# A change to a kernel

A Trainium2 kernel in Tile for eight cores. Each change is traced through the code before it is run; then its result is given, and at the end why.

## The inputs

From the reference program:

~~~python
kernel_name = 'mk_prb_d2_jaxref_r4_d173a2'
~~~

The reference program's inputs, by name, type and shape, before any split over the cores:

~~~text
L0_attn_x: bfloat16 [8, 512, 256]
L0_attn_Wqkv: bfloat16 [16, 256, 48]
L0_attn_bqkv: bfloat16 [16, 48]
L0_attn_Wout: bfloat16 [256, 256]
L0_attn_bout: bfloat16 [256]
L0_ffn_gate_w: bfloat16 [8, 256]
L0_ffn_gate_b: bfloat16 [8]
L0_ffn_w1: bfloat16 [8, 256, 352]
L0_ffn_b1: bfloat16 [8, 352]
L0_ffn_w3: bfloat16 [8, 256, 352]
L0_ffn_b3: bfloat16 [8, 352]
L0_ffn_w2: bfloat16 [8, 352, 256]
L0_ffn_b2: bfloat16 [8, 256]
L0_ffn_sw1: bfloat16 [256, 352]
L0_ffn_sb1: bfloat16 [352]
L0_ffn_sw3: bfloat16 [256, 352]
L0_ffn_sb3: bfloat16 [352]
L0_ffn_sw2: bfloat16 [352, 256]
L0_ffn_sb2: bfloat16 [256]
L1_attn_Wz: bfloat16 [4, 256, 64]
L1_attn_bz: bfloat16 [4, 64]
L1_attn_Wh: bfloat16 [4, 256, 64]
L1_attn_bh: bfloat16 [4, 64]
L1_attn_Wg: bfloat16 [256, 256]
L1_attn_bg: bfloat16 [256]
L1_ffn_gate: bfloat16 [8, 256]
L1_ffn_corr_bias: bfloat16 [8]
L1_ffn_w1: bfloat16 [8, 128, 128]
L1_ffn_w2: bfloat16 [8, 128, 128]
L1_ffn_fc1_w: bfloat16 [128, 256]
L1_ffn_fc2_w: bfloat16 [256, 128]
L1_ffn_up_w: bfloat16 [1024, 256]
L1_ffn_down_w: bfloat16 [256, 1024]
~~~

## The kernel

This version passes the check below.

~~~python
import concourse.bass as bass
import concourse.tile as tile
from concourse import mybir
from concourse.masks import make_identity
BF = mybir.dt.bfloat16
F16 = mybir.dt.float16
F32 = mybir.dt.float32
ACT = mybir.ActivationFunctionType
ALU = mybir.AluOpType
AX = mybir.AxisListType
H0 = 352
NCH = 25
def input_shard_spec():
    return {"L0_attn_x": (("core_a", "core_b", "hbm"), None, None)}
def kernel(tc: tile.TileContext, ins: dict, outs: list) -> None:
    nc = tc.nc
    out = outs[0]
    ins = {k: v[:] for k, v in ins.items()}
    nosync = mybir.DependencyInfo(mybir.DependencyClass.NoSync, mybir.DependencyReason.DATA)
    def bc(ap, shape):
        return ap.to_broadcast(shape)
    with (
        tc.sbuf_pool(name="const", bufs=1) as cp,
        tc.sbuf_pool(name="work", bufs=1) as wp,
        tc.psum_pool(name="psS", bufs=4) as psS,
        tc.psum_pool(name="psU", bufs=2) as psU,
        tc.psum_pool(name="psV", bufs=2) as psV,
        tc.sbuf_pool(name="l0", bufs=1) as p0,
    ):
        attcm = tc.sbuf_pool(name="att", bufs=1)
        pa = attcm.__enter__()
        cur = [pa]
        def ptS(shape, dt=F32):
            return psS.tile(shape, dt, tag="S", name="S")
        def ptX(shape, dt=F32):
            return psU.tile(shape, dt, tag="U", name="U")
        def ptV(shape, dt=F32):
            return psV.tile(shape, dt, tag="V", name="V")
        xs = cp.tile([128, 4, 256], BF, name="xs")
        xsrc = ins["L0_attn_x"].rearrange("o (t p) d -> p (o t) d", p=128)
        for t in range(0, 4, 2):
            nc.sync.dma_start(out=xs[:, t:t + 2, :], in_=xsrc[:, t:t + 2, :])
        def flat(n, c=128):
            a = ins[n].flatten() if len(ins[n].shape) > 1 else ins[n]
            return a.rearrange("(r c) -> r c", c=c)
        prowA = cp.tile([40, 128], BF, name="prowA")
        bq = ins["L0_attn_bqkv"].rearrange("(g i) e -> g i e", i=4)
        prow3 = prowA.rearrange("p (i e) -> p i e", i=4)
        q2 = nc.scalar
        q2.dma_start(out=prow3[0:4], in_=bq[:, :, 0:32])
        q2.dma_start(out=prow3[4:8], in_=bq[:, :, 16:48])
        q2.dma_start(out=prowA[8:24, :], in_=flat("L0_ffn_gate_w"))
        q2.dma_start(out=prowA[24:40, :], in_=flat("L1_ffn_gate"))
        wqkv = pa.tile([128, 2, 16, 48], BF, name="wqkv")
        for k in range(2):
            nc.sync.dma_start(
                out=wqkv[:, k],
                in_=ins["L0_attn_Wqkv"][:, k * 128:(k + 1) * 128, :].rearrange("h p e -> p h e"),
            )
        bvrow = cp.tile([1, 16, 16], BF, name="bvrow")
        nc.sync.dma_start(out=bvrow[:], in_=ins["L0_attn_bqkv"][:, 32:48].rearrange("(o h) e -> o h e", o=1))
        prow = cp.tile([64, 128], BF, name="prow")
        nc.vector.memset(prow[:], 0.0)
        q2 = nc.sync
        for nm, r0 in (("1", 0), ("3", 25)):
            q2.dma_start(out=prow[r0:r0 + 22, :], in_=flat("L0_ffn_b" + nm))
            q2.dma_start(out=prow[r0 + 22:r0 + 24, :], in_=ins["L0_ffn_sb" + nm][0:256].rearrange("(r c) -> r c", c=128))
            q2.dma_start(out=prow[r0 + 24:r0 + 25, 0:96], in_=ins["L0_ffn_sb" + nm][256:352].rearrange("(r c) -> r c", c=96))
        gb0 = cp.tile([128, 8], BF, name="gb0")
        q2.dma_start(out=gb0[:], in_=ins["L0_ffn_gate_b"].partition_broadcast(128))
        w1s = p0.tile([128, 2, 9 * H0], BF, name="w1s")
        w3s = p0.tile([128, 2, 9 * H0], BF, name="w3s")
        w2s = p0.tile([128, NCH, 256], BF, name="w2s")
        for (dst, nm) in ((w3s, "L0_ffn_sw3"), (w1s, "L0_ffn_sw1")):
            nc.sync.dma_start(out=dst[:, :, 8 * H0:9 * H0], in_=ins[nm].rearrange("(k p) h -> p k h", p=128))
        def load_up(e0, n=2):
            for (dst, nm) in ((w3s, "L0_ffn_w3"), (w1s, "L0_ffn_w1")):
                for k in range(2):
                    nc.sync.dma_start(
                        out=dst[:, k, e0 * H0:(e0 + n) * H0].rearrange("p (e h) -> p e h", e=n),
                        in_=ins[nm][e0:e0 + n, k * 128:(k + 1) * 128, :].rearrange("e p h -> p e h"),
                    )
        load_up(0)
        l1w2 = pa.tile([128, 8, 128], BF, name="l1w2")
        nc.sync.dma_start(out=l1w2[:], in_=ins["L1_ffn_w2"].rearrange("e p c -> p e c"))
        for e0 in (2, 4, 6):
            load_up(e0)
        upT = cp.tile([128, 2, 1024], BF, name="upT")
        dnT = cp.tile([128, 8, 256], BF, name="dnT")
        w1T = cp.tile([128, 8, 128], BF, name="w1T")
        fcT = cp.tile([128, 4, 128], BF, name="fcT")
        wouts = p0.tile([128, 2, 256], BF, name="wouts")
        nc.sync.dma_start(out=wouts[:], in_=ins["L0_attn_Wout"].rearrange("(k p) d -> p k d", p=128))
        nc.sync.dma_start(out=w2s[:, 22:24, :], in_=ins["L0_ffn_sw2"][0:256, :].rearrange("(c p) d -> p c d", p=128))
        nc.sync.dma_start(out=w2s[0:96, 24, :], in_=ins["L0_ffn_sw2"][256:352, :])
        w2f = ins["L0_ffn_w2"].rearrange("e h d -> (e h) d").rearrange("(c p) d -> p c d", p=128)
        nc.sync.dma_start(out=w2s[:, 0:11, :], in_=w2f[:, 0:11, :])
        nc.sync.dma_start(out=w2s[:, 11:22, :], in_=w2f[:, 11:22, :])
        nc.sync.dma_start_transpose(out=upT[:], in_=ins["L1_ffn_up_w"])
        nc.sync.dma_start_transpose(out=dnT[:], in_=ins["L1_ffn_down_w"])
        nc.sync.dma_start_transpose(out=w1T[:].rearrange("p e c -> p (e c)"), in_=ins["L1_ffn_w1"].rearrange("e p c -> (e p) c"))
        nc.sync.dma_start_transpose(out=fcT[:, 0:2, :], in_=ins["L1_ffn_fc1_w"])
        nc.sync.dma_start_transpose(out=fcT[:, 2:4, :].rearrange("p a b -> p (a b)"), in_=ins["L1_ffn_fc2_w"])
        b2c = cp.tile([10, 256], BF, name="b2c")
        q2.dma_start(out=b2c[0:8, :], in_=ins["L0_ffn_b2"][:, :])
        q2.dma_start(out=b2c[8:9, :], in_=ins["L0_ffn_sb2"].rearrange("(r c) -> r c", r=1))
        q2.dma_start(out=b2c[9:10, :], in_=ins["L0_attn_bout"].rearrange("(r c) -> r c", r=1))
        prow1 = cp.tile([6, 128], BF, name="prow1")
        q2.dma_start(out=prow1[0:2, :], in_=flat("L1_attn_bz"))
        q2.dma_start(out=prow1[2:4, :], in_=flat("L1_attn_bh"))
        q2.dma_start(out=prow1[4:6, :], in_=flat("L1_attn_bg"))
        gb1 = cp.tile([128, 8], BF, name="gb1")
        q2.dma_start(out=gb1[:], in_=ins["L1_ffn_corr_bias"].partition_broadcast(128))
        wz = cp.tile([128, 2, 4, 64], BF, name="wz")
        wh = cp.tile([128, 2, 4, 64], BF, name="wh")
        for k in range(2):
            nc.sync.dma_start(out=wz[:, k], in_=ins["L1_attn_Wz"][:, k * 128:(k + 1) * 128, :].rearrange("n p c -> p n c"))
            nc.sync.dma_start(out=wh[:, k], in_=ins["L1_attn_Wh"][:, k * 128:(k + 1) * 128, :].rearrange("n p c -> p n c"))
        wg = cp.tile([128, 2, 256], BF, name="wg")
        nc.sync.dma_start(out=wg[:], in_=ins["L1_attn_Wg"].rearrange("(k p) d -> p k d", p=128))
        half = cp.tile([128, 4], F32, name="half")
        nc.gpsimd.memset(half[:], -0.5)
        idf = cp.tile([128, 128], F32, name="idf")
        make_identity(nc, idf[:])
        idh = cp.tile([128, 128], F16, name="idh")
        nc.gpsimd.tensor_copy(idh[:], idf[:])
        idb = cp.tile([128, 128], BF, name="idb")
        nc.gpsimd.tensor_copy(idb[:], idf[:])
        iot = cp.tile([128, 8], F32, name="iot")
        nc.gpsimd.iota(iot[:], pattern=[[-1, 8]], base=8, channel_multiplier=0, allow_small_or_imprecise_dtypes=True)
        onesr = cp.tile([1, 128], BF, name="onesr")
        nc.gpsimd.memset(onesr[:], 1.0)
        vaug = pa.tile([128, 4, 16, 17], BF, name="vaug")
        nc.gpsimd.memset(vaug[:, :, :, 16:17], 1.0)
        rwT = cp.tile([10, 512], F16, name="rwT")
        nc.gpsimd.memset(rwT[:], 1.0)
        sel = cp.tile([8, 8, 128], F16, name="sel")
        nc.gpsimd.memset(sel[:], 1.0)
        nc.gpsimd.affine_select(out=sel[:], in_=sel[:], pattern=[[-1, 8], [0, 128]], compare_op=ALU.is_equal, fill=0.0, base=0, channel_multiplier=1)
        def small(nm, shape, dt=F32):
            return wp.tile(list(shape), dt, name=nm)
        def layernorm_T(src, t0, nt, xnT, lo, pfx):
            st = small(pfx + "st", (128, nt, 6))
            mv = small(pfx + "mv", (128, nt, 2))
            ve = small(pfx + "ve", (128, nt))
            rs = small(pfx + "rs", (128, nt))
            xh = cur[0].tile([128, nt, 256], F16, name=pfx + "xh")
            xl = cur[0].tile([128, nt, 256], F16, name=pfx + "xl")
            for t in range(nt):
                nc.vector.bn_stats(st[:, t, :], src[:, t, :])
                nc.vector.bn_aggr(mv[:, t, :], st[:, t, :])
            nc.vector.tensor_scalar(out=ve[:], in0=mv[:, :, 1], scalar1=1e-5, scalar2=None, op0=ALU.add)
            nc.gpsimd.tensor_tensor(out=rs[:], in0=ve[:], in1=half[:, 0:nt], op=ALU.pow)
            for t in range(nt):
                nc.vector.tensor_scalar(out=xh[:, t, :], in0=src[:, t, :], scalar1=mv[:, t, 0:1], scalar2=rs[:, t:t + 1], op0=ALU.subtract, op1=ALU.mult)
            for u in range(0, nt, 2):
                pt = ptS([128, 2, 256], F16)
                for t in range(2):
                    for k in range(2):
                        nc.tensor.transpose(pt[:, k, t * 128:(t + 1) * 128], xh[:, u + t, k * 128:(k + 1) * 128], idh[:])
                s = slice((t0 + u) * 128, (t0 + u + 2) * 128)
                nc.scalar.activation(xnT[:, 0, s], pt[:, 0, :], ACT.Copy)
                nc.vector.tensor_copy(xnT[:, 1, s], pt[:, 1, :])
            for u in range(0, nt, 2):
                xf = cur[0].tile([128, 2, 256], F32, name=pfx + "xf", bufs=2)
                for t in range(2):
                    nc.vector.tensor_scalar(out=xf[:, t, :], in0=src[:, u + t, :], scalar1=mv[:, u + t, 0:1], scalar2=rs[:, u + t:u + t + 1], op0=ALU.subtract, op1=ALU.mult)
                nc.gpsimd.tensor_tensor(out=xl[:, u:u + 2, :], in0=xf[:], in1=xh[:, u:u + 2, :], op=ALU.subtract)
            s = slice(t0 * 128, (t0 + nt) * 128)
            pt = ptX([128, 2, nt * 128], F16)
            for t in range(nt):
                for k in range(2):
                    nc.tensor.transpose(pt[:, k, t * 128:(t + 1) * 128], xl[:, t, k * 128:(k + 1) * 128], idh[:])
            nc.vector.tensor_copy(lo[:, :, s], pt[:])
        def router_logits(xnT, lo, t0, nt, gT):
            lp = ptX([128, nt, 8])
            for t in range(nt):
                n = 0
                for src in (xnT, lo):
                    for k in range(2):
                        nc.tensor.matmul(lp[:, t, :], lhsT=src[:, k, (t0 + t) * 128:(t0 + t + 1) * 128], rhs=gT[:, k::2], start=(n == 0), stop=(n == 3))
                        n += 1
            return lp
        def top2(v, nt, pfx):
            sh = [128, nt, 8]
            cur = v
            ohs = []
            for i in range(2):
                m = small(f"{pfx}m{i}", (128, nt))
                nc.vector.tensor_reduce(out=m[:], in_=cur[:], axis=AX.X, op=ALU.max)
                eq = small(f"{pfx}eq{i}", sh)
                nc.vector.tensor_tensor(out=eq[:], in0=cur[:], in1=bc(m[:].unsqueeze(2), sh), op=ALU.is_equal)
                tt = small(f"{pfx}t{i}", sh)
                nc.vector.tensor_tensor(out=tt[:], in0=eq[:], in1=bc(iot[:].unsqueeze(1), sh), op=ALU.mult)
                mm = small(f"{pfx}mm{i}", (128, nt))
                nc.vector.tensor_reduce(out=mm[:], in_=tt[:], axis=AX.X, op=ALU.max)
                oh = small(f"{pfx}oh{i}", sh)
                nc.vector.tensor_tensor(out=oh[:], in0=tt[:], in1=bc(mm[:].unsqueeze(2), sh), op=ALU.is_equal)
                ohs.append(oh)
                if i == 0:
                    v2 = small(f"{pfx}v2", sh)
                    nc.vector.scalar_tensor_tensor(out=v2[:], in0=oh[:], scalar=-1e30, in1=cur[:], op0=ALU.mult, op1=ALU.add)
                    cur = v2
            msk = small(f"{pfx}msk", sh)
            nc.vector.tensor_tensor(out=msk[:], in0=ohs[0][:], in1=ohs[1][:], op=ALU.add)
            return msk
        def weights_T(w, dst, nt):
            tp = ptX([8, nt * 128], F16)
            for t in range(nt):
                nc.tensor.transpose(tp[:, t * 128:(t + 1) * 128], w[:, t, :], idh[:])
            nc.vector.tensor_copy(dst, tp[:])
        wu = ptX([128, 512])
        for i in range(14):
            nc.tensor.matmul(wu[:, 0:128], lhsT=idb[:], rhs=idb[:], start=True, stop=True)
        xnT = cp.tile([128, 2, 512], F16, name="xnT")
        xlo = pa.tile([128, 2, 512], F16, name="xlo")
        layernorm_T(xs, 0, 4, xnT, xlo, "a")
        pp = ptX([128, 40], BF)
        nc.tensor.transpose(pp[:], prowA[:], idb[0:40, 0:40])
        pcA = cp.tile([128, 8], F32, name="pcA")
        nc.scalar.activation(pcA[:], pp[:, 0:8], ACT.Copy)
        gTs = cp.tile([128, 32], BF, name="gTs")
        nc.scalar.activation(gTs[:], pp[:, 8:40], ACT.Copy)
        wqk = pa.tile([128, 2, 2, 16, 32], BF, name="wqk")
        for k in range(2):
            nc.vector.tensor_copy(wqk[:, k, 0], wqkv[:, k, :, 0:32])
            nc.vector.tensor_copy(wqk[:, k, 1], wqkv[:, k, :, 16:48])
        qT = pa.tile([128, 4, 512], BF, name="qT")
        kT = pa.tile([128, 4, 512], BF, name="kT")
        for g in range(4):
            qk = [ptS([128, 512]), ptS([128, 512])]
            for j in range(2):
                for k in range(2):
                    nc.tensor.matmul(qk[j][:], lhsT=wqk[:, k, j, 4 * g:4 * g + 4, :], rhs=xnT[:, k, :], start=(k == 0), stop=(k == 1))
            nc.vector.tensor_scalar(out=qT[:, g, :], in0=qk[0][:], scalar1=pcA[:, g:g + 1], scalar2=None, op0=ALU.add)
            nc.scalar.activation(kT[:, g, :], qk[1][:], ACT.Identity, bias=pcA[:, 4 + g:5 + g])
        for tp in range(2):
            vp = ptX([128, 2, 256])
            for t2 in range(2):
                t = tp * 2 + t2
                for k in range(2):
                    nc.tensor.matmul(vp[:, t2, :], lhsT=xnT[:, k, t * 128:(t + 1) * 128], rhs=wqkv[:, k, :, 32:48], start=(k == 0), stop=False)
                nc.tensor.matmul(vp[:, t2, :], lhsT=onesr[:], rhs=bvrow[:], start=False, stop=True)
            nc.vector.tensor_copy(vaug[:, 2 * tp:2 * tp + 2, :, 0:16], vp[:].rearrange("p t (h e) -> p t h e", e=16))
        y = cp.tile([128, 4, 256], BF, name="y")
        exps = []
        ls = cp.tile([128, 4, 4, 4], F32, name="ls")
        def sc_mm(S, off, g, i, j):
            w = 512 - 128 * j
            nc.tensor.matmul(
                S[:, off:off + w],
                lhsT=kT[32 * i:32 * i + 16, g, 128 * j:128 * (j + 1)],
                rhs=qT[32 * i:32 * i + 16, g, 128 * j:512],
                start=True, stop=True, tile_position=(32 * i, 0),
            )
        def do_exp(S, nm, step):
            P = pa.tile([128, 512], BF, tag="pt", name=nm, bufs=22)
            exps.append(nc.scalar.activation(P[:], S[:], ACT.Exp, scale=0.25))
            v = P[:].rearrange("p (q c) -> p q c", c=128)[:, 0::step, :]
            nc.gpsimd.affine_select(out=v, in_=v, pattern=[[0, -(-4 // step)], [1, 128]], compare_op=ALU.is_ge, fill=0.0, base=0, channel_multiplier=-1)
            return P
        pp = ptX([128, 64], BF)
        nc.tensor.transpose(pp[:], prow[:], idb[0:64, 0:64])
        pc = cp.tile([128, 64], F32, name="pc")
        nc.vector.tensor_copy(pc[:], pp[:])
        silus = []
        order = [22, 23, 24] + list(range(22))
        slot = {}
        pairs = [[22, 23], [24]] + [[c, c + 1] for c in range(0, 22, 2)]
        for pi, grp in enumerate(pairs):
            for b, c in enumerate(grp):
                slot[c] = (pi, b)
        g_all = p0.tile([128, NCH, 512], F16, name="g_all")
        def csize(c):
            return 96 if c == 24 else 128
        uts = {}
        def up_chunk(c, early):
            pi, b = slot[c]
            if pi not in uts:
                uts[pi] = p0.tile([128, 2, 512], F32, name="ut", bufs=6)
            ut = uts[pi]
            M = csize(c)
            h3 = wp.tile([128, 512], F32, name="h3", bufs=2)
            pt = ptX if early else ptS
            hb, ha = pt([128, 512]), pt([128, 512])
            for (h, ws) in ((hb, w3s), (ha, w1s)):
                for k in range(2):
                    nc.tensor.matmul(h[:M], lhsT=ws[:, k, 128 * c:128 * c + M], rhs=xnT[:, k, :], start=(k == 0), stop=(k == 1))
            if early:
                nc.vector.tensor_scalar(out=h3[:M, :], in0=hb[:M], scalar1=pc[:M, 25 + c:26 + c], scalar2=None, op0=ALU.add)
            else:
                nc.scalar.activation(h3[:M, :], hb[:M], ACT.Identity, bias=pc[:M, 25 + c:26 + c])
            nc.vector.scalar_tensor_tensor(out=ut[:M, b, :], in0=ha[:M], scalar=pc[:M, c:c + 1], in1=h3[:M, :], op0=ALU.add, op1=ALU.mult)
        def silu_pair(pi):
            ut = uts[pi]
            grp = pairs[pi]
            M = csize(grp[0])
            n = len(grp)
            if grp[0] >= 22:
                si = nc.scalar.activation(g_all[:M, grp[0]:grp[0] + n, :], ut[:M, 0:n, :], ACT.Silu)
            else:
                si = nc.scalar.activation(ut[:M, 0:n, :], ut[:M, 0:n, :], ACT.Silu)
                for b, c in enumerate(grp):
                    eng = nc.gpsimd if b == 1 else nc.vector
                    eng.tensor_tensor(out=g_all[:, c, :], in0=ut[:, b, :], in1=rwb[:, chunk_rw[c], :], op=ALU.mult)
            silus.append(si)
            tc.add_manual_dep(si.ins, exps[-1].ins.name, nosync, reason="act tables")
        def route():
            sh4 = [128, 4, 8]
            lp = router_logits(xnT, xlo, 0, 4, gTs[:, 0:16])
            rm = small("rm", (128, 4))
            nc.vector.tensor_reduce(out=rm[:], in_=lp[:], axis=AX.X, op=ALU.max)
            rl = small("rl", sh4)
            nc.vector.tensor_tensor(out=rl[:], in0=lp[:], in1=bc(rm[:].unsqueeze(2), sh4), op=ALU.subtract)
            re = small("re", sh4)
            exps.append(nc.scalar.activation(re[:], rl[:], ACT.Exp))
            rsum = small("rsum", (128, 4))
            nc.vector.tensor_reduce(out=rsum[:], in_=re[:], axis=AX.X, op=ALU.add)
            nc.vector.reciprocal(rsum[:], rsum[:])
            sc = small("sc", sh4)
            nc.vector.tensor_tensor(out=sc[:], in0=re[:], in1=bc(rsum[:].unsqueeze(2), sh4), op=ALU.mult)
            bs = small("bs", sh4)
            nc.vector.tensor_tensor(out=bs[:], in0=sc[:], in1=bc(gb0[:].unsqueeze(1), sh4), op=ALU.add)
            msk = top2(bs, 4, "r0")
            rw0 = small("rw0", sh4, dt=F16)
            nc.vector.tensor_tensor(out=rw0[:], in0=sc[:], in1=msk[:], op=ALU.mult)
            weights_T(rw0, rwT[0:8, :], 4)
            rwd = nc.dram_tensor("rw_scratch", [8, 512], F16)
            nc.sync.dma_start(out=rwd[:, :], in_=rwT[0:8, :])
            rwb = p0.tile([128, 14, 512], F16, name="rwb")
            nc.sync.dma_start(out=rwb[:, 0:8, :], in_=rwd[:, :].partition_broadcast(128))
            chunk_rw = {}
            nmix = 8
            for c in range(22):
                ea, eb = (128 * c) // H0, (128 * c + 127) // H0
                if ea == eb:
                    chunk_rw[c] = ea
                else:
                    pb = eb * H0 - 128 * c
                    nc.sync.dma_start(out=rwb[0:pb, nmix, :], in_=rwd[ea, :].partition_broadcast(pb))
                    nc.sync.dma_start(out=rwb[pb:128, nmix, :], in_=rwd[eb, :].partition_broadcast(128 - pb))
                    chunk_rw[c] = nmix
                    nmix += 1
            return rwb, chunk_rw
        EARLY = {1: [22], 2: [23], 3: [24], 5: [0], 6: [1], 7: [2], 8: [3]}
        step = [0]
        def fill():
            n = step[0]
            step[0] += 1
            for c in EARLY.get(n, ()):
                up_chunk(c, True)
        for G in range(2):
            blk = {}
            for gg in range(2):
                g = 2 * G + gg
                Ss = [ptS([128, 512]) for _ in range(4)]
                for i in range(4):
                    sc_mm(Ss[i], 0, g, i, 0)
                for i in range(4):
                    blk[(g, i, 0)] = (do_exp(Ss[i], f"p0_{g}{i}", 4), 0)
                if g == 0:
                    rwb, chunk_rw = route()
                fill()
                Ss = [ptS([128, 512]) for _ in range(4)]
                for j, off in ((1, 0), (3, 384)):
                    for i in range(4):
                        sc_mm(Ss[i], off, g, i, j)
                for i in range(4):
                    P = do_exp(Ss[i], f"p1_{g}{i}", 3)
                    blk[(g, i, 1)] = (P, 0)
                    blk[(g, i, 3)] = (P, 384)
                fill()
            Ss = [ptS([128, 512]) for _ in range(4)]
            for gg in range(2):
                for i in range(4):
                    sc_mm(Ss[i], 256 * gg, 2 * G + gg, i, 2)
            for i in range(4):
                P = do_exp(Ss[i], f"p2_{G}{i}", 2)
                for gg in range(2):
                    blk[(2 * G + gg, i, 2)] = (P, 256 * gg)
            fill()
            for gg in range(2):
                g = 2 * G + gg
                pv = ptV([128, 4, 4, 17])
                for i in range(4):
                    for t in range(4):
                        for j in range(t + 1):
                            P, off = blk[(g, i, j)]
                            o = off + (t - j) * 128
                            nc.tensor.matmul(pv[:, t, i, :], lhsT=P[:, o:o + 128], rhs=vaug[:, j, 4 * g + i, :], start=(j == 0), stop=(j == t))
                nc.vector.reciprocal(ls[:, g], pv[:, :, :, 16])
                for t in range(4):
                    nc.vector.tensor_tensor(
                        out=y[:, t, 64 * g:64 * g + 64].rearrange("p (h e) -> p h e", e=16),
                        in0=pv[:, t, :, 0:16], in1=bc(ls[:, g, t, :].unsqueeze(2), [128, 4, 16]), op=ALU.mult)
        x1 = cp.tile([128, 4, 256], F32, name="x1")
        accs = [None, None]
        def down_start(h):
            accs[h] = ptV([128, 2, 256])
            for t2 in range(2):
                t = 2 * h + t2
                nc.tensor.matmul(accs[h][:, t2, :], lhsT=rwT[:, t * 128:(t + 1) * 128], rhs=b2c[:], start=(t2 == 0), stop=False, skip_group_check=True)
        def down_pair(h, pi):
            for c in pairs[pi]:
                M = csize(c)
                for t2 in range(2):
                    t = 2 * h + t2
                    nc.tensor.matmul(accs[h][:, t2, :], lhsT=g_all[:M, c, t * 128:(t + 1) * 128], rhs=w2s[:M, c, :], start=False, stop=False, skip_group_check=True)
        def down_end(h):
            for t2 in range(2):
                t = 2 * h + t2
                for k in range(2):
                    nc.tensor.matmul(accs[h][:, t2, :], lhsT=yT[:, k, t * 128:(t + 1) * 128], rhs=wouts[:, k, :], start=False, stop=(k == 1), skip_group_check=True)
            for t2 in range(2):
                t = 2 * h + t2
                nc.vector.tensor_tensor(out=x1[:, t, :], in0=accs[h][:, t2, :], in1=xs[:, t, :], op=ALU.add)
        down_start(0)
        late = [c for c in order if not any(c in v for v in EARLY.values())]
        todo = 0
        for pi in range(len(pairs)):
            silu_pair(pi)
            for c in late[2 * pi:2 * pi + 2]:
                up_chunk(c, False)
            if pi >= 4:
                down_pair(0, todo)
                todo += 1
        while todo < len(pairs):
            down_pair(0, todo)
            todo += 1
        pre = small("pre", (1, 1))
        pi_ = nc.scalar.activation(pre[:], half[0:1, 0:1], ACT.Sigmoid)
        tc.add_manual_dep(pi_.ins, silus[-1].ins.name, nosync, reason="act tables")
        yT = p0.tile([128, 2, 512], BF, name="yT")
        yp = ptX([128, 2, 512], BF)
        for t in range(4):
            for k in range(2):
                nc.tensor.transpose(yp[:, k, t * 128:(t + 1) * 128], y[:, t, k * 128:(k + 1) * 128], idb[:])
        nc.vector.tensor_copy(yT[:], yp[:])
        cE = cp.tile([128, 8, 256], BF, name="cE")
        for e0 in range(0, 8, 2):
            cpz = ptX([128, 2, 256])
            for e in range(2):
                nc.tensor.matmul(cpz[:, e, :], lhsT=l1w2[:, e0 + e, :], rhs=fcT[:, 2:4, :].rearrange("p a b -> p (a b)"), start=True, stop=True)
            nc.vector.tensor_copy(cE[:, e0:e0 + 2, :], cpz[:])
        pp = ptX([128, 6], BF)
        nc.tensor.transpose(pp[:], prow1[:], idb[0:6, 0:6])
        pc1 = cp.tile([128, 6], F32, name="pc1")
        nc.vector.tensor_copy(pc1[:], pp[:])
        attcm.__exit__(None, None, None)
        l1cm = tc.sbuf_pool(name="l1", bufs=1, reuse_waits="tile")
        p1 = l1cm.__enter__()
        cur[0] = p1
        xnT1 = p1.tile([128, 2, 512], F16, name="xnT1")
        xlo1 = p1.tile([128, 2, 512], F16, name="xlo1")
        hT = p1.tile([128, 2, 512], F16, name="hT")
        mine = p1.tile([128, 4, 256], BF, name="mine")
        every = p1.tile([128, 2, 8, 512], BF, name="every")
        sh2 = [128, 2, 8]
        def ln1(h):
            layernorm_T(x1[:, 2 * h:2 * h + 2, :], 2 * h, 2, xnT1, xlo1, "b")
        def mix(h):
            tk = slice(256 * h, 256 * h + 256)
            lp = router_logits(xnT1, xlo1, 2 * h, 2, gTs[:, 16:32])
            zh = [ptS([128, 2, 256]), ptS([128, 2, 256])]
            for n, (ws, c) in enumerate(((wz, 0), (wz, 1), (wh, 0), (wh, 1))):
                for k in range(2):
                    nc.tensor.matmul(zh[n // 2][:, n % 2, :], lhsT=ws[:, k, 2 * c:2 * c + 2, :], rhs=xnT1[:, k, tk], start=(k == 0), stop=(k == 1))
            s1 = small("s1", sh2)
            nc.scalar.activation(s1[:], lp[:], ACT.Sigmoid)
            za = p1.tile([128, 2, 256], F32, name="za", bufs=1)
            zz = p1.tile([128, 2, 256], F32, name="zz", bufs=2)
            bb = p1.tile([128, 2, 256], F32, name="bb", bufs=2)
            for c in range(2):
                nc.scalar.activation(zz[:, c, :], zh[0][:, c, :], ACT.Sigmoid, bias=pc1[:, c:c + 1])
            sf = small("sf", sh2)
            nc.vector.tensor_tensor(out=sf[:], in0=s1[:], in1=bc(gb1[:].unsqueeze(1), sh2), op=ALU.add)
            v5 = sf[:].rearrange("p t (g a b) -> p (t g) a b", g=2, a=2)
            hi = small("hi", (128, 4, 2))
            lw = small("lw", (128, 4, 2))
            nc.vector.tensor_tensor(out=hi[:], in0=v5[:, :, :, 0], in1=v5[:, :, :, 1], op=ALU.max)
            nc.vector.tensor_tensor(out=lw[:], in0=v5[:, :, :, 0], in1=v5[:, :, :, 1], op=ALU.min)
            t1 = small("t1", (128, 4))
            t2_ = small("t2_", (128, 4))
            t3 = small("t3", (128, 4))
            nc.vector.tensor_tensor(out=t1[:], in0=hi[:, :, 0], in1=hi[:, :, 1], op=ALU.max)
            nc.vector.tensor_tensor(out=t2_[:], in0=hi[:, :, 0], in1=hi[:, :, 1], op=ALU.min)
            nc.vector.tensor_tensor(out=t3[:], in0=lw[:, :, 0], in1=lw[:, :, 1], op=ALU.max)
            nc.vector.tensor_tensor(out=t2_[:], in0=t2_[:], in1=t3[:], op=ALU.max)
            gs = small("gs", (128, 2, 2))
            nc.vector.tensor_tensor(out=gs[:].rearrange("p t g -> p (t g)"), in0=t1[:], in1=t2_[:], op=ALU.add)
            gm = small("gm", (128, 2, 2))
            nc.vector.tensor_tensor(out=gm[:, :, 0], in0=gs[:, :, 0], in1=gs[:, :, 1], op=ALU.is_ge)
            nc.vector.tensor_tensor(out=gm[:, :, 1], in0=gs[:, :, 0], in1=gs[:, :, 1], op=ALU.is_lt)
            sm = small("sm", sh2)
            nc.vector.tensor_tensor(out=sm[:].rearrange("p t (g a) -> p (t g) a", g=2), in0=sf[:].rearrange("p t (g a) -> p (t g) a", g=2),
                                    in1=bc(gm[:].rearrange("p t g -> p (t g)").unsqueeze(2), [128, 4, 4]), op=ALU.mult)
            msk = top2(sm, 2, "r1")
            wr = small("wr", sh2)
            nc.vector.tensor_tensor(out=wr[:], in0=s1[:], in1=msk[:], op=ALU.mult)
            wsum = small("wsum", (128, 2))
            nc.vector.tensor_reduce(out=wsum[:], in_=wr[:], axis=AX.X, op=ALU.add)
            nc.vector.tensor_scalar(out=wsum[:], in0=wsum[:], scalar1=1e-20, scalar2=None, op0=ALU.add)
            nc.vector.reciprocal(wsum[:], wsum[:])
            wn = small("wn", sh2, dt=F16)
            nc.vector.tensor_tensor(out=wn[:], in0=wr[:], in1=bc(wsum[:].unsqueeze(2), sh2), op=ALU.mult)
            wT1 = p1.tile([8, 256], F16, name="wT1", bufs=2)
            weights_T(wn, wT1[:], 2)
            nc.gpsimd.tensor_scalar(out=za[:], in0=zz[:], scalar1=-1.0, scalar2=1.0, op0=ALU.mult, op1=ALU.add)
            for c in range(2):
                nc.vector.scalar_tensor_tensor(out=bb[:, c, :], in0=zh[1][:, c, :], scalar=pc1[:, 2 + c:3 + c], in1=zz[:, c, :], op0=ALU.add, op1=ALU.mult)
            for c in range(2):
                init = 0.0 if h == 0 else hT[:, c, 255:256]
                nc.vector.tensor_tensor_scan(out=hT[:, c, tk], data0=za[:, c, :], data1=bb[:, c, :], initial=init, op0=ALU.mult, op1=ALU.add)
            r2s = []
            for c0 in range(0, 8, 2):
                up = ptS([128, 2, 256])
                for b in range(2):
                    c = c0 + b
                    for k in range(2):
                        nc.tensor.matmul(up[:, b, :], lhsT=upT[:, k, 128 * c:128 * (c + 1)], rhs=xnT1[:, k, tk], start=(k == 0), stop=(k == 1))
                r = p1.tile([128, 2, 256], BF, name="r", bufs=4)
                nc.scalar.activation(r[:], up[:], ACT.Relu)
                r2 = p1.tile([128, 2, 256], BF, name="r2", bufs=6)
                (nc.gpsimd if c0 % 4 else nc.vector).tensor_tensor(out=r2[:], in0=r[:], in1=r[:], op=ALU.mult)
                r2s.append(r2)
            lt = ptX([128, 256])
            for k in range(2):
                nc.tensor.matmul(lt[:], lhsT=fcT[:, k, :], rhs=xnT1[:, k, tk], start=(k == 0), stop=(k == 1))
            latT = p1.tile([128, 256], F16, name="latT", bufs=2)
            nc.scalar.activation(latT[:], lt[:], ACT.Copy)
            acc = ptV([128, 2, 256])
            first = [True]
            def accmm(t2, lhsT, rhs, sl=slice(0, 256), last=False):
                nc.tensor.matmul(acc[:, t2, sl], lhsT=lhsT, rhs=rhs, start=first[0], stop=last, skip_group_check=True)
                first[0] = False
            for c in range(8):
                for t2 in range(2):
                    accmm(t2, r2s[c // 2][:, c % 2, t2 * 128:(t2 + 1) * 128], dnT[:, c, :])
            gp = ptX([128, 2, 256])
            gt = p1.tile([128, 2, 256], F16, name="gt", bufs=2)
            gh = p1.tile([128, 2, 256], F16, name="gh", bufs=2)
            for c in range(2):
                for k in range(2):
                    nc.tensor.matmul(gp[:, c, :], lhsT=wg[:, k, 128 * c:128 * (c + 1)], rhs=hT[:, k, tk], start=(k == 0), stop=(k == 1))
            for c in range(2):
                nc.scalar.activation(gt[:, c, :], gp[:, c, :], ACT.Sigmoid, bias=pc1[:, 4 + c:5 + c])
            nc.vector.tensor_tensor(out=gh[:], in0=gt[:], in1=hT[:, :, tk], op=ALU.mult)
            return wT1, latT, acc, accmm, gh
        def experts(h, st):
            wT1, latT, acc, accmm, gh = st
            for e0 in range(0, 8, 2):
                wb_ps = ptS([128, 2, 256])
                for b in range(2):
                    nc.tensor.matmul(wb_ps[:, b, :], lhsT=sel[:, e0 + b, :], rhs=wT1[:], start=True, stop=True)
                wb = p1.tile([128, 2, 256], BF, name="wb", bufs=2)
                nc.scalar.activation(wb[:], wb_ps[:], ACT.Copy)
                up = ptS([128, 2, 256])
                for b in range(2):
                    nc.tensor.matmul(up[:, b, :], lhsT=w1T[:, e0 + b, :], rhs=latT[:], start=True, stop=True)
                r = p1.tile([128, 2, 256], BF, name="r", bufs=4)
                nc.scalar.activation(r[:], up[:], ACT.Relu)
                rr = p1.tile([128, 2, 256], BF, name="rr", bufs=2)
                nc.vector.tensor_tensor(out=rr[:], in0=r[:], in1=wb[:], op=ALU.mult)
                rq = p1.tile([128, 2, 256], BF, name="rq", bufs=2)
                nc.vector.tensor_tensor(out=rq[:], in0=rr[:], in1=r[:], op=ALU.mult)
                for b in range(2):
                    for t2 in range(2):
                        accmm(t2, rq[:, b, t2 * 128:(t2 + 1) * 128], cE[:, e0 + b, :])
            for t2 in range(2):
                for c in range(2):
                    accmm(t2, gh[:, c, t2 * 128:(t2 + 1) * 128], idh[:], slice(c * 128, (c + 1) * 128), last=(c == 1))
            for t2 in range(2):
                t = 2 * h + t2
                nc.vector.tensor_tensor(out=mine[:, t, :], in0=acc[:, t2, :], in1=x1[:, t, :], op=ALU.add)
            ev = every[:, h]
            with tc.collective(replica_groups=[list(range(8))], shared_outs=[ev], sems=1) as cc:
                (recv,) = cc.sems
                cc.remote_dma_broadcast_einops(ev, mine[:, 2 * h:2 * h + 2, :].rearrange("p t d -> p (t d)"), remote_sem=recv, repeat="R p f -> S p R f")
                cc.wait_inc(recv, 16, acquire=[ev])
            for t in range(2):
                row = 256 * h + 128 * t
                nc.sync.dma_start(out=out[:, row:row + 128, :].rearrange("r p d -> p r d"), in_=ev[:, :, 256 * t:256 * t + 256])
        down_end(0)
        ln1(0)
        sts = [mix(0)]
        down_start(1)
        for pi in range(len(pairs)):
            down_pair(1, pi)
        down_end(1)
        ln1(1)
        sts.append(mix(1))
        experts(0, sts[0])
        experts(1, sts[1])
        l1cm.__exit__(None, None, None)
~~~

## The check

Each version is built for the chip and then run in the instruction-level simulator with its race detector on. The run must end, and the outputs must be finite and agree with the reference within bounds. A version can fail by a data race, a semaphore race, a deadlock, NaN or inf, wrong values, a read of memory that it has not written, or a refusal by the build. The simulator fills memory that was never written with NaN and refuses most reads of bytes that still belong to an earlier tile. Tile gives a tile its slot at its first write; tiles of one tag take their slots in the order in which the code first writes them, while other ready work may be reordered; a deadlock over slots is found when the kernel is built.

## Change 1, to the kernel above

~~~diff
--- before.py
+++ after.py
@@ -234,14 +234,6 @@
                     nc.tensor.matmul(qk[j][:], lhsT=wqk[:, k, j, 4 * g:4 * g + 4, :], rhs=xnT[:, k, :], start=(k == 0), stop=(k == 1))
             nc.vector.tensor_scalar(out=qT[:, g, :], in0=qk[0][:], scalar1=pcA[:, g:g + 1], scalar2=None, op0=ALU.add)
             nc.scalar.activation(kT[:, g, :], qk[1][:], ACT.Identity, bias=pcA[:, 4 + g:5 + g])
-        for tp in range(2):
-            vp = ptX([128, 2, 256])
-            for t2 in range(2):
-                t = tp * 2 + t2
-                for k in range(2):
-                    nc.tensor.matmul(vp[:, t2, :], lhsT=xnT[:, k, t * 128:(t + 1) * 128], rhs=wqkv[:, k, :, 32:48], start=(k == 0), stop=False)
-                nc.tensor.matmul(vp[:, t2, :], lhsT=onesr[:], rhs=bvrow[:], start=False, stop=True)
-            nc.vector.tensor_copy(vaug[:, 2 * tp:2 * tp + 2, :, 0:16], vp[:].rearrange("p t (h e) -> p t h e", e=16))
         y = cp.tile([128, 4, 256], BF, name="y")
         exps = []
         ls = cp.tile([128, 4, 4, 4], F32, name="ls")
@@ -259,10 +251,6 @@
             v = P[:].rearrange("p (q c) -> p q c", c=128)[:, 0::step, :]
             nc.gpsimd.affine_select(out=v, in_=v, pattern=[[0, -(-4 // step)], [1, 128]], compare_op=ALU.is_ge, fill=0.0, base=0, channel_multiplier=-1)
             return P
-        pp = ptX([128, 64], BF)
-        nc.tensor.transpose(pp[:], prow[:], idb[0:64, 0:64])
-        pc = cp.tile([128, 64], F32, name="pc")
-        nc.vector.tensor_copy(pc[:], pp[:])
         silus = []
         order = [22, 23, 24] + list(range(22))
         slot = {}
@@ -274,23 +262,24 @@
         def csize(c):
             return 96 if c == 24 else 128
         uts = {}
-        def up_chunk(c, early):
+        h3s = {}
+        def up_half(c, half, early):
             pi, b = slot[c]
             if pi not in uts:
                 uts[pi] = p0.tile([128, 2, 512], F32, name="ut", bufs=6)
-            ut = uts[pi]
             M = csize(c)
-            h3 = wp.tile([128, 512], F32, name="h3", bufs=2)
-            pt = ptX if early else ptS
-            hb, ha = pt([128, 512]), pt([128, 512])
-            for (h, ws) in ((hb, w3s), (ha, w1s)):
-                for k in range(2):
-                    nc.tensor.matmul(h[:M], lhsT=ws[:, k, 128 * c:128 * c + M], rhs=xnT[:, k, :], start=(k == 0), stop=(k == 1))
+            ws = w1s if half else w3s
+            h = ptX([128, 512]) if early else ptS([128, 512])
+            for k in range(2):
+                nc.tensor.matmul(h[:M], lhsT=ws[:, k, 128 * c:128 * c + M], rhs=xnT[:, k, :], start=(k == 0), stop=(k == 1))
+            if half:
+                nc.vector.scalar_tensor_tensor(out=uts[pi][:M, b, :], in0=h[:M], scalar=pc[:M, c:c + 1], in1=h3s[c][:M, :], op0=ALU.add, op1=ALU.mult)
+                return
+            h3s[c] = wp.tile([128, 512], F32, name="h3", bufs=2)
             if early:
-                nc.vector.tensor_scalar(out=h3[:M, :], in0=hb[:M], scalar1=pc[:M, 25 + c:26 + c], scalar2=None, op0=ALU.add)
+                nc.vector.tensor_scalar(out=h3s[c][:M, :], in0=h[:M], scalar1=pc[:M, 25 + c:26 + c], scalar2=None, op0=ALU.add)
             else:
-                nc.scalar.activation(h3[:M, :], hb[:M], ACT.Identity, bias=pc[:M, 25 + c:26 + c])
-            nc.vector.scalar_tensor_tensor(out=ut[:M, b, :], in0=ha[:M], scalar=pc[:M, c:c + 1], in1=h3[:M, :], op0=ALU.add, op1=ALU.mult)
+                nc.scalar.activation(h3s[c][:M, :], h[:M], ACT.Identity, bias=pc[:M, 25 + c:26 + c])
         def silu_pair(pi):
             ut = uts[pi]
             grp = pairs[pi]
@@ -305,7 +294,7 @@
                     eng.tensor_tensor(out=g_all[:, c, :], in0=ut[:, b, :], in1=rwb[:, chunk_rw[c], :], op=ALU.mult)
             silus.append(si)
             tc.add_manual_dep(si.ins, exps[-1].ins.name, nosync, reason="act tables")
-        def route():
+        def route_a():
             sh4 = [128, 4, 8]
             lp = router_logits(xnT, xlo, 0, 4, gTs[:, 0:16])
             rm = small("rm", (128, 4))
@@ -324,12 +313,14 @@
             msk = top2(bs, 4, "r0")
             rw0 = small("rw0", sh4, dt=F16)
             nc.vector.tensor_tensor(out=rw0[:], in0=sc[:], in1=msk[:], op=ALU.mult)
+            return rw0
+        chunk_rw = {}
+        rwb = p0.tile([128, 14, 512], F16, name="rwb")
+        def route_b(rw0):
             weights_T(rw0, rwT[0:8, :], 4)
             rwd = nc.dram_tensor("rw_scratch", [8, 512], F16)
             nc.sync.dma_start(out=rwd[:, :], in_=rwT[0:8, :])
-            rwb = p0.tile([128, 14, 512], F16, name="rwb")
             nc.sync.dma_start(out=rwb[:, 0:8, :], in_=rwd[:, :].partition_broadcast(128))
-            chunk_rw = {}
             nmix = 8
             for c in range(22):
                 ea, eb = (128 * c) // H0, (128 * c + 127) // H0
@@ -341,58 +332,72 @@
                     nc.sync.dma_start(out=rwb[pb:128, nmix, :], in_=rwd[eb, :].partition_broadcast(128 - pb))
                     chunk_rw[c] = nmix
                     nmix += 1
-            return rwb, chunk_rw
-        EARLY = {1: [22], 2: [23], 3: [24], 5: [0], 6: [1], 7: [2], 8: [3]}
-        step = [0]
-        def fill():
-            n = step[0]
-            step[0] += 1
-            for c in EARLY.get(n, ()):
-                up_chunk(c, True)
-        for G in range(2):
-            blk = {}
-            for gg in range(2):
-                g = 2 * G + gg
-                Ss = [ptS([128, 512]) for _ in range(4)]
-                for i in range(4):
-                    sc_mm(Ss[i], 0, g, i, 0)
-                for i in range(4):
-                    blk[(g, i, 0)] = (do_exp(Ss[i], f"p0_{g}{i}", 4), 0)
-                if g == 0:
-                    rwb, chunk_rw = route()
-                fill()
-                Ss = [ptS([128, 512]) for _ in range(4)]
-                for j, off in ((1, 0), (3, 384)):
-                    for i in range(4):
-                        sc_mm(Ss[i], off, g, i, j)
-                for i in range(4):
-                    P = do_exp(Ss[i], f"p1_{g}{i}", 3)
-                    blk[(g, i, 1)] = (P, 0)
-                    blk[(g, i, 3)] = (P, 384)
-                fill()
-            Ss = [ptS([128, 512]) for _ in range(4)]
-            for gg in range(2):
-                for i in range(4):
-                    sc_mm(Ss[i], 256 * gg, 2 * G + gg, i, 2)
-            for i in range(4):
-                P = do_exp(Ss[i], f"p2_{G}{i}", 2)
-                for gg in range(2):
-                    blk[(2 * G + gg, i, 2)] = (P, 256 * gg)
-            fill()
-            for gg in range(2):
-                g = 2 * G + gg
-                pv = ptV([128, 4, 4, 17])
-                for i in range(4):
-                    for t in range(4):
-                        for j in range(t + 1):
-                            P, off = blk[(g, i, j)]
-                            o = off + (t - j) * 128
-                            nc.tensor.matmul(pv[:, t, i, :], lhsT=P[:, o:o + 128], rhs=vaug[:, j, 4 * g + i, :], start=(j == 0), stop=(j == t))
+        def v_proj(tp):
+            vp = ptX([128, 2, 256])
+            for t2 in range(2):
+                t = tp * 2 + t2
+                for k in range(2):
+                    nc.tensor.matmul(vp[:, t2, :], lhsT=xnT[:, k, t * 128:(t + 1) * 128], rhs=wqkv[:, k, :, 32:48], start=(k == 0), stop=False)
+                nc.tensor.matmul(vp[:, t2, :], lhsT=onesr[:], rhs=bvrow[:], start=False, stop=True)
+            nc.vector.tensor_copy(vaug[:, 2 * tp:2 * tp + 2, :, 0:16], vp[:].rearrange("p t (h e) -> p t h e", e=16))
+        def prep_pc():
+            pp = ptX([128, 64], BF)
+            nc.tensor.transpose(pp[:], prow[:], idb[0:64, 0:64])
+            nc.vector.tensor_copy(pc[:], pp[:])
+        pc = cp.tile([128, 64], F32, name="pc")
+        early = order[0:9]
+        halves = [(c, h) for c in early for h in range(2)]
+        PT = {}
+        pvs = {}
+        def unit_scores(u):
+            G, v = divmod(u, 10)
+            tiles = [ptS([128, 512]) for _ in range(2)]
+            g, kind, ip = (2 * G + v // 4, (v % 4) // 2, v % 2) if v < 8 else (2 * G, 2, v - 8)
+            heads = (2 * ip, 2 * ip + 1)
+            parts = {0: ((g, 0, 0),), 1: ((g, 1, 0), (g, 3, 384)), 2: ((g, 2, 0), (g + 1, 2, 256))}[kind]
+            for gq, j, off in parts:
+                for i, S in zip(heads, tiles):
+                    sc_mm(S, off, gq, i, j)
+            for i, S in zip(heads, tiles):
+                P = do_exp(S, f"p{kind}_{g}{i}", (4, 3, 2)[kind])
+                for gq, j, off in parts:
+                    PT[(gq, i, j)] = (P, off)
+        def pv_head(g, i):
+            if g not in pvs:
+                pvs[g] = ptV([128, 4, 4, 17])
+            pv = pvs[g]
+            for t in range(4):
+                for j in range(t + 1):
+                    P, off = PT[(g, i, j)]
+                    o = off + (t - j) * 128
+                    nc.tensor.matmul(pv[:, t, i, :], lhsT=P[:, o:o + 128], rhs=vaug[:, j, 4 * g + i, :], start=(j == 0), stop=(j == t))
+            if i == 3:
                 nc.vector.reciprocal(ls[:, g], pv[:, :, :, 16])
                 for t in range(4):
                     nc.vector.tensor_tensor(
                         out=y[:, t, 64 * g:64 * g + 64].rearrange("p (h e) -> p h e", e=16),
                         in0=pv[:, t, :, 0:16], in1=bc(ls[:, g, t, :].unsqueeze(2), [128, 4, 16]), op=ALU.mult)
+        with tc.manual_schedule(engines={mybir.EngineType.PE}):
+            unit_scores(0)
+            unit_scores(1)
+            for u in range(20):
+                if u == 0:
+                    rw0 = route_a()
+                    prep_pc()
+                elif u < 3:
+                    v_proj(u - 1)
+                else:
+                    up_half(*halves[u - 3], True)
+                if u == 9:
+                    route_b(rw0)
+                if 12 <= u < 20:
+                    pv_head(*divmod(u - 12, 4))
+                if u < 18:
+                    unit_scores(u + 2)
+            up_half(*halves[17], True)
+        for g in range(2, 4):
+            for i in range(4):
+                pv_head(g, i)
         x1 = cp.tile([128, 4, 256], F32, name="x1")
         accs = [None, None]
         def down_start(h):
@@ -415,13 +420,14 @@
                 t = 2 * h + t2
                 nc.vector.tensor_tensor(out=x1[:, t, :], in0=accs[h][:, t2, :], in1=xs[:, t, :], op=ALU.add)
         down_start(0)
-        late = [c for c in order if not any(c in v for v in EARLY.values())]
+        late = order[9:]
         todo = 0
         for pi in range(len(pairs)):
             silu_pair(pi)
             for c in late[2 * pi:2 * pi + 2]:
-                up_chunk(c, False)
-            if pi >= 4:
+                up_half(c, 0, False)
+                up_half(c, 1, False)
+            if pi >= 5:
                 down_pair(0, todo)
                 todo += 1
         while todo < len(pairs):
~~~

### Trace

1. The hunks in order.
- Hunk 1 removes the V projection loop (tag U, writes `vaug`) from before attention.
- Hunk 2 removes the `pc` transpose and copy.
- Hunk 3 splits `up_chunk` into `up_half(c, half, early)`: one PSUM tile per half, `h3s[c]` kept in tag h3 with 2 buffers, `uts` in tag ut with 6.
- Hunks 4 to 6 split `route` into `route_a` and `route_b`, and hoist `chunk_rw` and `rwb`. They add `v_proj`, `prep_pc`, `unit_scores` (two S tiles and two `pt` tiles per unit) and `pv_head`, and place a 20-trip loop under `tc.manual_schedule(engines={mybir.EngineType.PE})`.
- Hunk 7 changes `late` to `order[9:]`, calls both halves, and starts `down_pair` at `pi >= 5`.

2. Does each moved name have its bytes in time? `pc` is created before the loop and written by `prep_pc()` at u=0; its first reader is `up_half(*halves[0], True)` at u=3. `vaug` columns 0:16 are written by `v_proj(0)` and `v_proj(1)` at u=1 and 2; the first `pv_head` is at u=12. `rwb` is created early but first written in `route_b` at u=9, and read by `silu_pair` later. `chunk_rw` is filled at u=9 in the same dict. All of these close.

3. Do the halves pair up? `early = order[0:9]` is 22, 23, 24, 0, 1, 2, 3, 4, 5, so `halves` has 18 entries. Trips u=3..19 use indices 0..16, and index 17 follows the loop. Half 0 always writes `h3s[c]` before half 1 reads it, with one h3 live at a time in PE order, so 2 buffers suffice. `M` is 96 for chunk 24 on both halves. The operands remain PSUM read, SBUF write on VectorE with one PSUM tensor, which is legal.

4. The ut slots: the early chunks take pairs 0, 1, 2, 3, 4, five tiles. `late` is 6..21, sixteen chunks. At pi=0 chunks 6, 7 write pair 5 into the sixth slot. At pi=1 pair 6 needs pair 0's slot, which `silu_pair(0)` has already read. At pi=7 chunks 20, 21 write pair 12, and `silu_pair(12)` comes at pi=12. This closes.

5. The units: `divmod(u, 10)` gives G and v. Unit 0 is g=0, kind 0, heads 0 and 1; unit 1 is heads 2 and 3; units 2 and 3 are kind 1 of g=0; units 4 to 7 are g=1; unit 8 is kind 2, heads 0 and 1 for g=0 and 1; unit 9 is heads 2 and 3. `PT[(0, 0, j)]` is thus filled by units 0, 2 and 8, all before u=12. The last head of g=1, at u=19, needs units 5, 7 and 9, also filled. Offsets are 0, 0/384, 0/256 with `o = off + (t - j) * 128`: for j=3, t=3, o=384; for j=2, t=3, g odd, o=384. The indexing closes.

6. Is the S tag enough? `psS` has 4 banks and each unit takes 2, so unit n reuses the banks of unit n-2. Unit 2's matmuls wait for the exps of unit 0, which need only SBUF slots. The first trips run: scores 0, scores 1, route, scores 2. Nothing blocks here provided every exp can get its `pt` tile.

7. Can every exp get its tile? `do_exp` still says `P = pa.tile([128, 512], BF, tag="pt", name=nm, bufs=22)`. Numbering P tiles from 0, unit n writes tiles 2n and 2n+1. Units 0 to 10 write tiles 0..21 and fill all 22 slots. Unit 11 writes tile 22, which needs a slot that an earlier tile has given up.

8. Which earlier tile is released, and when? A P tile's last readers are the `pv_head` matmuls. These first occur under `if 12 <= u < 20: pv_head(*divmod(u - 12, 4))`, so tile 0 is freed by `pv_head(0, 0)` at u=12. No tile is freed before that.

9. What stands ahead of it on TensorE? Trip u ends with `unit_scores(u + 2)`. Trip 9 issues scores 11, trip 10 scores 12, trip 11 scores 13, and trip 12 issues `up_half(*halves[9], True)` and then `pv_head(0, 0)`. The listed engine's work is held in the written order by the manual schedule, so `pv_head(0, 0)` cannot start before scores 13.

10. Can scores 13 start? Its S tiles are numbers 26 and 27 in a 4-slot tag. Tiles 22, 23 (unit 11) and 24, 25 (unit 12) hold all four banks. Tile 26 needs tile 22 read out by unit 11's exp. That exp writes P tile 22, which has no slot until `pv_head(0, 0)`. Unit 12's exps need P tiles 24 and 25, further behind in the same tag, so they give no bank either.

11. The cycle is therefore: scores 13 on TensorE waits for a bank from exp 11; exp 11 waits for a `pt` slot from `pv_head(0, 0)`; `pv_head(0, 0)` stands behind scores 13 in the fixed TensorE order. Could another tag or engine break it? The `ptX` tiles of trips 9 to 11 are emptied by VectorE and do not touch S or pt. The Pool `affine_select` works in place on tiles already held. The old code had 40 P tiles over the same 22 slots, but its TensorE work was free to be reordered and all of G=0's `pv` matmuls came in the code before G=1's later blocks: P tile 22 was written after 20 tiles became releasable.

12. The rest, briefly. `psV` holds g=0 and g=1, then g=2 and g=3 take their slots once normalised, then `down_start(0)`. `down_pair` ends with all 13 pairs through the `while`. The zero regions of `pv` and `vp` groups are opened and closed one after another as before, so no partial sum loses its bits. None of these fails.

13. Forecast: the slot cycle of step 11 does not depend on timing, since it follows from 22 slots, 4 banks and a TensorE order that issues two units too many before the first release. It should be met while the kernel is built, ahead of any value. What uncertainty remains is how strictly the manual schedule holds TensorE's order.

Verdict before the run: it deadlocks (chance of passing: 6 in 100).

### Result

The version deadlocked.

~~~text
concourse.bass_interp.DeadlockException: Deadlock detected!
Tile p0_22_593 (needed by I-594, InstActivation from kernel.py::250) is waiting for a slot of tag 'pt' of pool 'att' (bufs=22); all of that tag's slots are held by p0_00_341, p0_01_344, p0_02_351, p0_03_354, p0_10_460, p0_11_463, p0_12_476, p0_13_479, p0_20_557, p0_21_560, p1_00_422, p1_01_425, p1_02_442, p1_03_445, p1_10_492, p1_11_495, p1_12_509, p1_13_512, p2_00_525, p2_01_528, p2_02_543, p2_03_546.
Tile S_620 (needed by I-622, InstMatmult from kernel.py::242) is waiting for a slot of tag 'S' (without tag= or offset=, a tile's tag is its name) of pool 'psS' (bufs=4); all of that tag's slots are held by S_589, S_590, S_603, S_604.
If the tiles on a line above must be live at the same time, raise bufs= for their tag or give some of them another tag.
Core 0, ins I-595, InstTensorScalarAffineSelect from kernel.py::252 deadlocked waiting for instruction I-594, InstActivation from kernel.py::250 to complete in instruction I-595
Core 0, ins I-597, InstActivation from kernel.py::250 deadlocked waiting for instruction I-594, InstActivation from kernel.py::250 to start in instruction I-597
Core 0, ins I-598, InstTensorScalarAffineSelect from kernel.py::252 deadlocked waiting for instruction I-597, InstActivation from kernel.py::250 to complete in instruction I-598
Core 0, ins I-610, InstActivation from kernel.py::250 deadlocked waiting for instruction I-597, InstActivation from kernel.py::250 to start in instruction I-610
Core 0, ins I-614, InstTensorScalarAffineSelect from /o
~~~

## Trying a fix

Steps 10 and 11 found it: p0_22_593 is unit 11's first P tile, S_589 to S_604 belong to units 11 and 12, S_620 to unit 13. The first pv_head must precede scores 13; moving the heads two trips earlier needs no SBUF beyond the 22 slots.

~~~diff
--- before.py
+++ after.py
@@ -391,6 +391,6 @@
                 if u == 9:
                     route_b(rw0)
-                if 12 <= u < 20:
-                    pv_head(*divmod(u - 12, 4))
+                if 10 <= u < 18:
+                    pv_head(*divmod(u - 10, 4))
                 if u < 18:
                     unit_scores(u + 2)
~~~

Head 0 needs units 0, 2 and 8, all issued before trip 10. Each g=0 head frees two P tiles, each g=1 head three. Before scores u+2, the 2u+2 tiles through exp u less those released never exceed 20. All eight heads still run, and pool sizes stay unchanged. A fault hidden behind the deadlock, in the PSUM or semaphore ordering of the manual schedule, remains the main risk, but none is visible. Chance of passing: 88 in 100.

The patched version passed the check.

The pass confirms that 22 slots suffice with the heads two trips earlier, where `pv_head(0, 0)` comes before scores 12. By the count, one trip earlier, just before scores 13, would also do; that was not run. The patch cures the fault and adds no order beyond the two-trip move; the patched version was not run on a chip. It leaves trips 18 and 19 without a head. "must precede scores 13" holds for 22 slots: by the count, `bufs=24` in `do_exp` would also do, untested and with its SBUF room unproven.

## Why change 1 failed

The rule comes from the code's order and slot counts: under a fixed TensorE order, the units issued before the first release may not exceed the units whose P tiles fit tag `pt` plus those that the four S slots can hold. In the kernel before the change all of G=0's `pv` matmuls preceded G=1's scores in the code, so its 20 tiles could be released, and TensorE had no manual schedule.

On a chip. The build stops while the instructions are being ordered, so no program exists and nothing reaches a chip.

The trace in hindsight. Steps 7 to 11 decided it: they give the first tile without a slot, the four held banks and the place of `pv_head(0, 0)`.

One statement in step 13 is false: "issues two units too many before the first release". The 22 `pt` slots take 11 units and 4 S slots carry two more, 13 in all, against 14 issued, so the excess is one.

The open doubt, how strictly the manual schedule holds TensorE's order, is settled: the fixed order did block the build. Step 12's view that the later accumulation is sound was not tested by the failing run; the patched version, with those lines otherwise unchanged, passed with values within bounds.

To carry over. When a change fixes one engine's issue order and delays the consumers of a rotating tag, count the tiles called for by the work that is ordered before the first release against that tag's `bufs` plus the work that the upstream PSUM slots can hold.
